# Decoder kernel: rebalancing the final expert-row combine across the scalar, Pool and vector engines, with the self-attention key-gather counter folded into another semaphore

A Trainium2 kernel in raw Bass, reviewed for correctness before it was run.

## The reference

~~~python
import numpy as np
import jax
import jax.numpy as jnp
def _softmax(x, axis=-1):
    return jax.nn.softmax(x, axis=axis)
def _gelu(x):
    return jax.nn.gelu(x, approximate=True)
def _silu(x):
    return jax.nn.silu(x)
def _sigmoid(x):
    return jax.nn.sigmoid(x)
def _layernorm(x, axis=-1, eps=1e-05):
    m = jnp.mean(x, axis=axis, keepdims=True)
    v = jnp.var(x, axis=axis, keepdims=True)
    return (x - m) / jnp.sqrt(v + eps)
def _scatter_add(tgt, idx, src, axis=0):
    return tgt.at[idx].add(src)
def _segment_sum(src, seg, n):
    return jax.ops.segment_sum(src, seg, n)
kernel_name = 'mk_decoder_preln_d1_seqx_r8_fce97c'
def setup_inputs(seed: int=0):
    np.random.seed(seed)
    _w = jnp.asarray
    def _rec_inputs():
        import jax
        import jax.numpy as jnp
        _rk = jax.random.key(seed)
        x = -0.0003929 + 0.9999 * jax.random.normal(jax.random.fold_in(_rk, 1), (16, 256, 128), jnp.float32)
        _lenS = 256 - jax.random.randint(jax.random.fold_in(_rk, 7), (16,), 0, max(1, 256 // 4) + 1, jnp.int32)
        _lenS2 = 64 - jax.random.randint(jax.random.fold_in(_rk, 8), (16,), 0, max(1, 64 // 4) + 1, jnp.int32)
        _ctx_768P = jax.random.normal(jax.random.fold_in(_rk, 11), (16, 16, 96), jnp.float32)
        _ctx_768c = jax.random.dirichlet(jax.random.fold_in(_rk, 511), 0.3 * jnp.ones((16,), jnp.float32), (16, 64))
        _ctx_768t = jnp.einsum('bsk,bkd->bsd', _ctx_768c, _ctx_768P)
        _ctx_768t = _ctx_768t * jax.lax.rsqrt(jnp.mean(jnp.square(_ctx_768t)) + 1e-12) * 0.953939
        ctx_768 = -0.00055796 + 0.999787 * (_ctx_768t + 0.3 * jax.random.normal(jax.random.fold_in(_rk, 611), (16, 64, 96), jnp.float32))
        return (x, ctx_768)
    x, ctx_768 = _rec_inputs()
    def _L0_attn_setup():
        import jax, jax.numpy as jnp
        import numpy as np
        import math
        EMBED_DIM = 128
        NUM_HEADS = 16
        HEAD_DIM = EMBED_DIM // NUM_HEADS
        BLOCK_SIZE = 64
        N_GLOBAL = 8
        def _sparse_mask(seq_len: int) -> jnp.ndarray:
            idx = jnp.arange(seq_len)
            block_id = idx // BLOCK_SIZE
            local = block_id[:, None] == block_id[None, :]
            gp = np.linspace(0, seq_len - 1, min(N_GLOBAL, seq_len)).astype(np.int64)
            is_global = jnp.zeros((seq_len,), dtype=bool).at[jnp.asarray(gp)].set(True)
            return local | is_global[:, None] | is_global[None, :]
        key = jax.random.key(seed)
        ks = jax.random.split(key, 9)
        E = EMBED_DIM
        s = 0.02
        return {'x': jax.random.normal(ks[0], (1, 512, E), dtype=jnp.float32), 'Wq': jax.random.normal(ks[1], (E, E), dtype=jnp.float32) * s, 'bq': jnp.zeros((E,), dtype=jnp.float32), 'Wk': jax.random.normal(ks[2], (E, E), dtype=jnp.float32) * s, 'bk': jnp.zeros((E,), dtype=jnp.float32), 'Wv': jax.random.normal(ks[3], (E, E), dtype=jnp.float32) * s, 'bv': jnp.zeros((E,), dtype=jnp.float32), 'Wo': jax.random.normal(ks[4], (E, E), dtype=jnp.float32) * s, 'bo': jnp.zeros((E,), dtype=jnp.float32)}
    _L0_attn_all = _L0_attn_setup()
    _L0_attn_in = {k: v for k, v in _L0_attn_all.items() if k in ('Wq', 'bq', 'Wk', 'bk', 'Wv', 'bv', 'Wo', 'bo')}
    del _L0_attn_all
    def _L0_xattn_setup():
        import jax, jax.numpy as jnp
        import numpy as np
        IMAGE_DIM = 128
        TEXT_DIM = 96
        NUM_HEADS = 16
        HEAD_DIM = IMAGE_DIM // NUM_HEADS
        key = jax.random.key(seed)
        ks = jax.random.split(key, 14)
        B, N, M = (4, 512, 64)
        s_img = 1.0 / np.sqrt(IMAGE_DIM)
        s_txt = 1.0 / np.sqrt(TEXT_DIM)
        s_ff = 1.0 / np.sqrt(2 * IMAGE_DIM)
        return {'x': jax.random.normal(ks[0], (B, N, IMAGE_DIM), jnp.float32), 'y': jax.random.normal(ks[1], (B, M, TEXT_DIM), jnp.float32), 'Wq': jax.random.normal(ks[2], (IMAGE_DIM, IMAGE_DIM), jnp.float32) * s_img, 'bq': jax.random.normal(ks[3], (IMAGE_DIM,), jnp.float32) * s_img, 'Wk': jax.random.normal(ks[4], (TEXT_DIM, IMAGE_DIM), jnp.float32) * s_txt, 'bk': jax.random.normal(ks[5], (IMAGE_DIM,), jnp.float32) * s_txt, 'Wv': jax.random.normal(ks[6], (TEXT_DIM, IMAGE_DIM), jnp.float32) * s_txt, 'bv': jax.random.normal(ks[7], (IMAGE_DIM,), jnp.float32) * s_txt, 'W1': jax.random.normal(ks[8], (IMAGE_DIM, 2 * IMAGE_DIM), jnp.float32) * s_img, 'b1': jax.random.normal(ks[9], (2 * IMAGE_DIM,), jnp.float32) * s_img, 'W2': jax.random.normal(ks[10], (2 * IMAGE_DIM, IMAGE_DIM), jnp.float32) * s_ff, 'b2': jax.random.normal(ks[11], (IMAGE_DIM,), jnp.float32) * s_ff}
    _L0_xattn_all = _L0_xattn_setup()
    _L0_xattn_in = {k: v for k, v in _L0_xattn_all.items() if k in ('Wq', 'bq', 'Wk', 'bk', 'Wv', 'bv', 'W1', 'b1', 'W2', 'b2')}
    del _L0_xattn_all
    def _L0_ffn_setup():
        import jax, jax.numpy as jnp
        import numpy as np
        D_MODEL = 128
        N_EXPERTS = 16
        TOP_K = 2
        EXPERT_DIM = 128
        SHARED_DIM = 256
        B, T = (2, 128)
        key = jax.random.key(seed)
        ks = jax.random.split(key, 7)
        std = 0.02
        return {'x': jax.random.normal(ks[0], (B, T, D_MODEL), dtype=jnp.float32), 'router_w': jax.random.normal(ks[1], (N_EXPERTS, D_MODEL), dtype=jnp.float32) * std, 'gate_up_w': jax.random.normal(ks[2], (N_EXPERTS, D_MODEL, 2 * EXPERT_DIM), dtype=jnp.float32) * std, 'down_w': jax.random.normal(ks[3], (N_EXPERTS, EXPERT_DIM, D_MODEL), dtype=jnp.float32) * std, 'shared_gate_w': jax.random.normal(ks[4], (SHARED_DIM, D_MODEL), dtype=jnp.float32) * std, 'shared_up_w': jax.random.normal(ks[5], (SHARED_DIM, D_MODEL), dtype=jnp.float32) * std, 'shared_down_w': jax.random.normal(ks[6], (D_MODEL, SHARED_DIM), dtype=jnp.float32) * std}
    _L0_ffn_all = _L0_ffn_setup()
    _L0_ffn_in = {k: v for k, v in _L0_ffn_all.items() if k in ('router_w', 'gate_up_w', 'down_w', 'shared_gate_w', 'shared_up_w', 'shared_down_w')}
    del _L0_ffn_all
    return {'x': x, 'ctx_768': ctx_768, 'L0_attn_Wq': _L0_attn_in['Wq'], 'L0_attn_bq': _L0_attn_in['bq'], 'L0_attn_Wk': _L0_attn_in['Wk'], 'L0_attn_bk': _L0_attn_in['bk'], 'L0_attn_Wv': _L0_attn_in['Wv'], 'L0_attn_bv': _L0_attn_in['bv'], 'L0_attn_Wo': _L0_attn_in['Wo'], 'L0_attn_bo': _L0_attn_in['bo'], 'L0_xattn_Wq': _L0_xattn_in['Wq'], 'L0_xattn_bq': _L0_xattn_in['bq'], 'L0_xattn_Wk': _L0_xattn_in['Wk'], 'L0_xattn_bk': _L0_xattn_in['bk'], 'L0_xattn_Wv': _L0_xattn_in['Wv'], 'L0_xattn_bv': _L0_xattn_in['bv'], 'L0_xattn_W1': _L0_xattn_in['W1'], 'L0_xattn_b1': _L0_xattn_in['b1'], 'L0_xattn_W2': _L0_xattn_in['W2'], 'L0_xattn_b2': _L0_xattn_in['b2'], 'L0_ffn_router_w': _L0_ffn_in['router_w'], 'L0_ffn_gate_up_w': _L0_ffn_in['gate_up_w'], 'L0_ffn_down_w': _L0_ffn_in['down_w'], 'L0_ffn_shared_gate_w': _L0_ffn_in['shared_gate_w'], 'L0_ffn_shared_up_w': _L0_ffn_in['shared_up_w'], 'L0_ffn_shared_down_w': _L0_ffn_in['shared_down_w']}
def reference(x, ctx_768, L0_attn_Wq, L0_attn_bq, L0_attn_Wk, L0_attn_bk, L0_attn_Wv, L0_attn_bv, L0_attn_Wo, L0_attn_bo, L0_xattn_Wq, L0_xattn_bq, L0_xattn_Wk, L0_xattn_bk, L0_xattn_Wv, L0_xattn_bv, L0_xattn_W1, L0_xattn_b1, L0_xattn_W2, L0_xattn_b2, L0_ffn_router_w, L0_ffn_gate_up_w, L0_ffn_down_w, L0_ffn_shared_gate_w, L0_ffn_shared_up_w, L0_ffn_shared_down_w):
    import jax
    import jax.numpy as jnp
    def _L0_attn_ref(x, Wq, bq, Wk, bk, Wv, bv, Wo, bo):
        import jax, jax.numpy as jnp
        import numpy as np
        import math
        EMBED_DIM = 128
        NUM_HEADS = 16
        HEAD_DIM = EMBED_DIM // NUM_HEADS
        BLOCK_SIZE = 64
        N_GLOBAL = 8
        def _sparse_mask(seq_len: int) -> jnp.ndarray:
            idx = jnp.arange(seq_len)
            block_id = idx // BLOCK_SIZE
            local = block_id[:, None] == block_id[None, :]
            gp = np.linspace(0, seq_len - 1, min(N_GLOBAL, seq_len)).astype(np.int64)
            is_global = jnp.zeros((seq_len,), dtype=bool).at[jnp.asarray(gp)].set(True)
            return local | is_global[:, None] | is_global[None, :]
        B, S, E = x.shape
        H, D = (NUM_HEADS, HEAD_DIM)
        mask = _sparse_mask(S)
        def split_heads(y):
            return y.reshape(B, S, H, D).transpose(0, 2, 1, 3)
        q = split_heads(x @ Wq + bq)
        k = split_heads(x @ Wk + bk)
        v = split_heads(x @ Wv + bv)
        scale = math.sqrt(D)
        scores = jnp.einsum('bhqd,bhkd->bhqk', q, k) / scale
        scores = jnp.where(mask[None, None], scores, -jnp.inf)
        attn = jax.nn.softmax(scores, axis=-1)
        out = jnp.einsum('bhqk,bhkd->bhqd', attn, v)
        out = out.transpose(0, 2, 1, 3).reshape(B, S, E)
        return out @ Wo + bo
    def _L0_xattn_ref(x, y, Wq, bq, Wk, bk, Wv, bv, W1, b1, W2, b2):
        import jax, jax.numpy as jnp
        import numpy as np
        IMAGE_DIM = 128
        TEXT_DIM = 96
        NUM_HEADS = 16
        HEAD_DIM = IMAGE_DIM // NUM_HEADS
        B, N, _ = x.shape
        M = y.shape[1]
        q = (x @ Wq + bq).reshape(B, N, NUM_HEADS, HEAD_DIM)
        k = (y @ Wk + bk).reshape(B, M, NUM_HEADS, HEAD_DIM)
        v = (y @ Wv + bv).reshape(B, M, NUM_HEADS, HEAD_DIM)
        scale = 1.0 / np.sqrt(HEAD_DIM)
        scores = jnp.einsum('bnhd,bmhd->bhnm', q, k) * scale
        attn = jax.nn.softmax(scores, axis=-1)
        out = jnp.einsum('bhnm,bmhd->bnhd', attn, v).reshape(B, N, IMAGE_DIM)
        h = jax.nn.relu(out @ W1 + b1)
        return h @ W2 + b2
    def _L0_ffn_ref(x, router_w, gate_up_w, down_w, shared_gate_w, shared_up_w, shared_down_w):
        import jax, jax.numpy as jnp
        import numpy as np
        D_MODEL = 128
        N_EXPERTS = 16
        TOP_K = 2
        EXPERT_DIM = 128
        SHARED_DIM = 256
        B, T = (2, 128)
        Bb, Tt, C = x.shape
        N = Bb * Tt
        E = gate_up_w.shape[0]
        logits = jnp.einsum('btc,ec->bte', x, router_w)
        top_vals, top_idx = jax.lax.top_k(logits, TOP_K)
        gates = jax.nn.sigmoid(top_vals)
        xf = x.reshape(N, C)
        sel = top_idx.reshape(N, TOP_K)
        gw = gates.reshape(N, TOP_K)
        w_full = jnp.zeros((N, E), dtype=x.dtype).at[jnp.arange(N)[:, None], sel].add(gw)
        gu = jnp.einsum('nc,ech->neh', xf, gate_up_w)
        gate, up = jnp.split(gu, 2, axis=-1)
        h = jax.nn.silu(gate) * up
        out_all = jnp.einsum('neh,ehc->nec', h, down_w)
        moe = jnp.einsum('ne,nec->nc', w_full, out_all).reshape(Bb, Tt, C)
        sg = jnp.einsum('btc,sc->bts', x, shared_gate_w)
        su = jnp.einsum('btc,sc->bts', x, shared_up_w)
        shared = jnp.einsum('bts,cs->btc', jax.nn.silu(sg) * su, shared_down_w)
        return moe + shared
    x = x + _L0_attn_ref(_layernorm(x, axis=-1), L0_attn_Wq, L0_attn_bq, L0_attn_Wk, L0_attn_bk, L0_attn_Wv, L0_attn_bv, L0_attn_Wo, L0_attn_bo)
    x = x + _L0_xattn_ref(_layernorm(x, axis=-1), ctx_768, L0_xattn_Wq, L0_xattn_bq, L0_xattn_Wk, L0_xattn_bk, L0_xattn_Wv, L0_xattn_bv, L0_xattn_W1, L0_xattn_b1, L0_xattn_W2, L0_xattn_b2)
    x = x + _L0_ffn_ref(_layernorm(x, axis=-1), L0_ffn_router_w, L0_ffn_gate_up_w, L0_ffn_down_w, L0_ffn_shared_gate_w, L0_ffn_shared_up_w, L0_ffn_shared_down_w)
    return x
_drawn_inputs = setup_inputs
def setup_inputs(seed=0):
    import zlib
    import numpy as np
    out = dict(_drawn_inputs(seed))
    spreads = {'L0_attn_bq': (0.0, 0.8),
     'L0_attn_bk': (0.0, 0.8),
     'L0_attn_bv': (0.0, 0.404),
     'L0_attn_bo': (0.0, 0.1)}
    factors = {'L0_attn_Wq': 8.0,
     'L0_attn_Wk': 8.0,
     'L0_attn_Wv': 8.0,
     'L0_attn_Wo': 3.001,
     'L0_xattn_bq': 3.824,
     'L0_xattn_bk': 8.0,
     'L0_ffn_router_w': 8.0,
     'L0_ffn_gate_up_w': 8.0,
     'L0_ffn_down_w': 8.0,
     'L0_ffn_shared_gate_w': 7.387,
     'L0_ffn_shared_up_w': 7.381,
     'L0_ffn_shared_down_w': 7.344}
    for name, (base, spread) in spreads.items():
        noise = np.random.default_rng([zlib.crc32(name.encode()), seed]).standard_normal(out[name].shape)
        drawn = base * np.exp(spread * noise) if base else spread * noise
        out[name] = jnp.asarray(drawn.astype(out[name].dtype))
    for name, factor in factors.items():
        out[name] = (out[name] * factor).astype(out[name].dtype)
    return out
~~~

## The kernel before

This version passed the check below.

Parts that the change does not touch are left out, as marked.

~~~python
import numpy as np
import concourse.bass as bass
from concourse import mybir
from contextlib import ExitStack
F32 = mybir.dt.float32
BF16 = mybir.dt.bfloat16
I32 = mybir.dt.int32
U32 = mybir.dt.uint32
ACT = mybir.ActivationFunctionType
ALU = mybir.AluOpType
AX = mybir.AxisListType
B, S, E = 16, 256, 128
M, EC = 64, 96
H, D = 16, 8
BLOCK, NGLOB = 64, 8
NB = S // BLOCK
PAIRS = H // 2
NT = B * S // 128
NE, TOPK, ED, SD = 16, 2, 128, 256
CAP = B * S + 128
TILES = B * S * TOPK // 128 + NE
ROWS = B * S * TOPK
SLOT = E + 16
RING, BACK = 16, 8
HELD = 16
KEPT = 8
EPS = 1e-5
SCALE = 1.0 / float(np.sqrt(D))
GLOBALS = [int(g) for g in np.linspace(0, S - 1, NGLOB)]
RUNS = [(GLOBALS[0], 1, 1, 0), (GLOBALS[1], GLOBALS[3] - GLOBALS[1], 4, 1), (GLOBALS[2], GLOBALS[4] - GLOBALS[2], 3, 5)]
G_ORDER = [a + s * i for a, s, c, _ in RUNS for i in range(c)]
assert sorted(G_ORDER) == GLOBALS
KEY_RUNS = [(f % BLOCK * NB + f // BLOCK, s % BLOCK * NB + s // BLOCK, c, a) for f, s, c, a in RUNS]
assert [k + s * i for k, s, c, _ in KEY_RUNS for i in range(c)] == [g % BLOCK * NB + g // BLOCK for g in G_ORDER]
Q_PART = (0, 0, 0, 1, 1, 2)
K_PART = (0, 1, 2, 0, 1, 0)
NP = len(Q_PART)
KROWS = 2 * NP * D
SHIFT = KROWS
STEP_PAIRS = ((0, 2), (4, 6), (1, 3), (5, 7))
def constant_columns():
# ... lines 42 to 56 left out
    c["experts"] = np.concatenate([np.tile(e, (128, 1)), np.tile(e * CAP, (128, 1)), p[:, None]], axis=1)
# ... lines 58 to 67 left out
def decoder(nc, t, out, phases="ABC"):
    ctx = ExitStack()
    with ctx:
        def sb(name, shape, dt=F32):
            return ctx.enter_context(nc.sbuf_tensor(name, shape, dt))
        class Sems:
            def __init__(self, prefix):
                self.prefix, self.made = prefix, {}
            def __call__(self, name):
                if name not in self.made:
                    self.made[name] = ctx.enter_context(nc.semaphore(self.prefix + name))
# ... lines 79 to 86 left out
        X = sb("x_rows", [128, NT, E])
# ... lines 88 to 166 left out
        topi = sb("topi", [128, 2, 8], U32)
        topf = sb("topf", [128, 2, TOPK])
        onehot = sb("onehot", [128, NT, TOPK, NE])
        both = sb("both", [128, 2, NE], BF16)
        counts = sb("counts", [128, 3, NE])
        rowpos = sb("rowpos", [128, 2, NE])
        slots = sb("slots", [128, 2 * TOPK])
        picked = sb("picked", [128, 2, TOPK, NE])
        sloti = [sb(f"sloti{i}", [128, 2 * TOPK], I32) for i in range(3)]
        used = [sb(f"used{i}", [128, NE]) for i in range(2)]
        plan = sb("plan", [128, 6, NE])
# ... lines 178 to 180 left out
        tile_row = sb("tile_row", [1, 2, 128], I32)
        gate = sb("gate", [128, NT * TOPK])
        late = cvbd_all[:, :, :, :].rearrange("p b j c -> p (b j c)")
        own = [sb(f"xt{i}", [128, SLOT]) for i in range(24)]
# ... lines 185 to 194 left out
        ring_space = [qs[0][:, :, :].rearrange("p j q -> p (j q)"), qs[1][:, :, :].rearrange("p j q -> p (j q)"),
                      kbd[1][:, :, :, :, :].rearrange("p j a k n -> p (j a k n)")]
        yrow = [ring_space[min(i // 2, 2)][:, 1024 * (i - 2 * min(i // 2, 2)):1024 * (i - 2 * min(i // 2, 2)) + 1024].bitcast(F32)
                .rearrange("p (k c) -> p k c", c=E) for i in range(BACK)]
        CV_BANKS = (6, 4, 5, 7)
        PS = [ctx.enter_context(nc.psum_tensor(f"ps{i}", [128, 512], F32)) for i in range(8)]
        A0, A1, MISC = PS[0], PS[1], PS[7]
        P1, P2, OD = PS[2:4], PS[4:6], PS[6]
        ATT_SPREAD = MISC[:, 256:256 + S]
        TT, GU, YT = PS[0:2], PS[2:4], (PS[4], PS[7])
        SHARED_IN, SHARED_OUT = PS[5:7], PS[5]
        ck_scr = nc.dram_tensor("ck_scr", (NP, 2 * D, PAIRS, 2 * B * M), BF16, kind="Internal").ap()
        xs = nc.dram_tensor("expert_in", (NE * CAP + NE * 128, SLOT), F32, kind="Internal").ap()
        ys = nc.dram_tensor("expert_out", (ROWS + 2 * NE * 128, E), F32, kind="Internal").ap()
        ROLLED = ()
        EARLY = 2
        FIRST_PIECE = 4
        TURNS = RING // 2
        ALONE = (3, 8, 13)
        STEPS = TILES // 2
        LATE = B // 2 - 1
        PIECE_STEPS = [FIRST_PIECE + 5 * k // 2 for k in range(3 * (LATE - EARLY))]
        assert PIECE_STEPS[-1] == STEPS - 1
        def piece(s):
            if s not in PIECE_STEPS:
                return 0, None
            k = PIECE_STEPS.index(s)
            return EARLY + k // 3, k % 3
        def step_loop(eng, step, most, before=None, mixed=None):
            def turn(i):
                if before:
                    before(i)
                for q in range(TURNS):
                    step(TURNS * i + q, i, q)
# ... lines 229 to 241 left out
        def due(m):
            return not isinstance(m, int) or 0 <= m < STEPS
        def loop(eng, body, alone=2):
            written = alone if eng.engine in ROLLED else B - 2
# ... lines 246 to 253 left out
        AHEAD, BEHIND = 3, 1
# ... lines 255 to 264 left out
        def has(x):
            return not isinstance(x, int) or 0 <= x < B
        def numbers(eng, where, most):
            return nc.values_load_multi_w_load_instructions(where, engines=[eng.engine], min_val=0, max_val=most,
                                                            skip_runtime_bounds_check_because="the plan keeps them in range")[1]
        CROSS = "B" in phases
        def routed(b):
            return "C" in phases and (not isinstance(b, int) or 0 <= b < B)
        def wait_apart(eng, *waits):
            held = [(sem, v if isinstance(v, int) else eng.to_reg(v)) for sem, v in waits]
            eng.wait_ge(w_("began"), 1)
            for sem, v in held:
                at_least(eng, sem, v)
        PLANNED = 14
        GOT = {True: 16 * 3 * NP, False: 16 * NP}
        def sent_back(q):
            return (e_(f"out{q}"), 0) if q < KEPT - 3 else (r_(f"sent{q + 3 - KEPT}"), 64 * len(range(q + 3 - KEPT, B, 3)))
        block = ctx.enter_context(nc.Block())
        @block.sync
        def _(sp):
            def load(dst, src, sem="weights", **how):
                sp.dma_start(dst, src, **how).then_inc(w_(sem), 16)
            xv = t["x"].rearrange("b (u p) c -> p (b u) c", p=128)
            load(X[:, 0:2, :], xv[:, 0:2, :], "x_first")
            vec = lambda name: t[name].rearrange("(p o) -> p o", o=1)
            of_rows = lambda name: t[name].rearrange("(j r) -> r j", j=PAIRS)
            load(constants[:, :], t["constants"])
            load(w_raw[:, 0, :], t["L0_attn_Wq"])
            load(w_raw[:, 1, :], t["L0_attn_Wk"])
            load(cols[:, 0:1], of_rows("L0_attn_bq"), allow_slow_non_contiguous=True)
            load(cols[:, 1:2], of_rows("L0_attn_bk"), allow_slow_non_contiguous=True)
# ... lines 296 to 371 left out
            def tiles_in(s, i, q):
# ... lines 373 to 380 left out
                for j in range(2):
                    sp.dma_start(xt[2 * (s % HELD) + j], xs[bass.ds(first[2 * q + j], 128), :]).then_inc(e_(f"in{q % 4}"), 16)
            step_loop(sp, tiles_in, 0, load_first)
            def rows_back(b):
                got, base = (g_(f"got{b % 4}"), 0) if b % BACK < 4 else (e_(f"in{b % 4}"), 16 * (TILES // 4))
                sp.dma_start(yrow[b % BACK][:, :, :].rearrange("p (u k) c -> p u (k c)", k=TOPK),
                             ys[512 * b:512 * (b + 1), :].rearrange("(u p k) c -> p u (k c)", p=128, k=TOPK)).then_inc(got, 16)
            for q in range(KEPT):
                sent, base = sent_back(q)
# ... lines 390 to 392 left out
            for b in range(B):
                sp.wait_ge(g_("x_out"), b + 1)
                if b + BACK < B:
                    rows_back(b + BACK)
                sp.dma_start(ov[:, 2 * b:2 * b + 2, :], X[:, 2 * b:2 * b + 2, :]).then_inc(w_("stored"), 16)
            sp.wait_ge(w_("stored"), 16 * B)
        @block.gpsimd
        def _(pool):
            g = nc.gpsimd
            def rstd_of(s, b, mv=mv, veps=veps, rstd=rstd):
                wait_apart(pool, (s("aggr"), 2 * b + 2), (s("norm"), 2 * b))
                g.tensor_scalar(veps[:, :], mv[:, :, 1], EPS, None, ALU.add).then_inc(s("veps"), 1)
                pool.wait_ge(s("veps"), b + 1)
                g.tensor_tensor(rstd[:, :], veps[:, :], minus_half[:, :], ALU.pow).then_inc(s("rstd"), 1)
            g.memset(minus_half[:, :], -0.5).then_inc(w_("began"), 1)
            g.memset(cvbd_all[:, :, :, :], 0.0).then_inc(w_("zeroed"), 1)
            rstd_of(s_, 0)
            pool.wait_ge(w_("weights"), 16 * W_LOADS)
            def order(i, w):
                n = w.shape[0]
# ... lines 413 to 418 left out
            def add_bias(s, b, bias):
                pool.wait_ge(s("norm"), 2 * b + 2)
                g.tensor_tensor(X[:, bass.ds(2 * b, 2), :], X[:, bass.ds(2 * b, 2), :],
                                bias.unsqueeze(1).to_broadcast([128, 2, E]), ALU.add).then_inc(s("x_biased"), 1)
            def self_global_columns(b):
                wait_apart(pool, (s_("xnT"), b + 1), (s_("vg_ps"), b))
                for first, step, n, to in RUNS:
                    last = g.tensor_copy(xg[:, :, to:to + n],
                                         xnT[:, first:first + step * (n - 1) + 1:step].unsqueeze(1).to_broadcast([128, H, n]))
                last.then_inc(s_("xg"), 1)
            def self_global_heads(b, p):
                pool.wait_ge(s_("qk32"), 2 * b + 2)
                for dst, at, runs in ((kg, S, KEY_RUNS), (qg, 0, RUNS)):
                    for first, step, n, to in runs:
                        src = qk[p][:, at + first:at + first + step * (n - 1) + 1:step]
                        last = g.tensor_tensor(dst[p][:, :, to:to + n], src.unsqueeze(1).to_broadcast([128, H, n]),
                                               head_of_row[:, :].unsqueeze(2).to_broadcast([128, H, n]), ALU.mult)
                    last.then_inc(s_("kgqg"), 1)
            def self_global_keys(b, p):
                pool.wait_ge(s_("got"), GOT[True] * b + GOT[True])
                at_least(pool, s_("gk_ps"), b)
                for first, step, n, to in KEY_RUNS:
                    last = g.tensor_copy(kbg_slots[0:KROWS, :, 1, :].rearrange("p j (a g) -> p j a g", a=2)[:, :, :, to:to + n],
                                         kbd[p][0:KROWS, :, :, :, :].rearrange("p j a k n -> p j a (k n)")[:, :, :, first:first + step * (n - 1) + 1:step])
                last.then_inc(s_("kbg"), 1)
            def lay_out_later_stages(b):
                pool.wait_ge(s_("kgqg"), 2 * b + 4)
                for p in range(2):
                    last = g.tensor_copy(ckbd[p][SHIFT:128, :, :, :], shift_pair.to_broadcast([32, PAIRS, 2, M]))
                last.then_inc(w_("set"), 1)
                pool.wait_ge(w_("set"), 1)
                g.tensor_copy(aheadb[:, :], ahead[:, :]).then_inc(w_("set"), 1)
                g.memset(zero_rows[:, :], 0.0).then_inc(w_("set"), 1)
                pool.wait_ge(w_("set"), 3)
                g.tensor_copy(zero_rows[:, E:E + 2 * NE].bitcast(I32), row_of[:, NT * TOPK:]).then_inc(w_("set"), 1)
                g.tensor_copy(used[0][:, :], experts[:, NE:2 * NE]).then_inc(w_("set"), 1)
            def self_body(b, p):
                if has(b):
                    self_global_keys(b, p)
                if has(b + 1):
                    self_global_heads(b + 1, 1 - p)
                if 9 <= b < 12:
# ... lines 461 to 467 left out
                if b == 0:
                    pool.wait_ge(s_("x_biased"), 2)
                    lay_out_later_stages(b)
                if has(b + 2):
                    self_global_columns(b + 2)
                if has(b):
                    pool.wait_ge(s_("gexp"), b + 1)
                    v = probs_g[:, :].rearrange("p (n q) -> p n q", n=NB)
                    g.tensor_tensor(v, v, outside[:, :].unsqueeze(2).to_broadcast([128, NB, BLOCK]), ALU.mult).then_inc(s_("gmasked"), 1)
            pool.wait_ge(w_("later"), 16 * W_LATER)
            order(3, cwk)
            self_global_columns(0)
            rstd_of(s_, 1)
            order(2, cwq)
            self_global_heads(0, 0)
            pool.wait_ge(w_("bo_"), 1)
            add_bias(s_, 0, bo_[:, :])
            rstd_of(s_, 2)
            self_global_columns(1)
            pool.wait_ge(s_("xg"), 2)
            self_loop(pool, self_body)
            pool.wait_ge(w_("set"), 8)
            if "B" in phases:
                def send(b, n):
                    if n == 0:
                        wait_apart(pool, (r_("slot"), b + 1), (r_("named"), b + 1), (r_("twin"), b + 1))
                    pool.indirect_dma_start(xs, bass.IndirectOffsetOnAxis(sloti[b % 3][:, n:n + 1], 0),
                                            xn3[b % 3][:, n // TOPK, n % TOPK, :], None).then_inc(r_(f"sent{b % 3}"), 16)
                def route_slots(b, p, between=lambda: None):
                    pool.wait_ge(r_("counts"), b + 1)
                    g.tensor_tensor(rowpos[:, :, :], counts[:, 0:2, :],
                                    used[p][:, :].unsqueeze(1).to_broadcast([128, 2, NE]), ALU.add).then_inc(r_("rowpos"), 1)
                    g.tensor_tensor(used[1 - p][:, :], counts[:, 2, :], used[p][:, :], ALU.add).then_inc(r_("rowpos"), 1)
                    wait_apart(pool, (r_("rowpos"), 2 * b + 2), (r_("onehot"), 2 * b + 2))
                    g.tensor_tensor(picked[:, :, :, :], onehot[:, bass.ds(2 * b, 2), :, :],
                                    rowpos[:, :, :].unsqueeze(2).to_broadcast([128, 2, TOPK, NE]), ALU.mult).then_inc(r_("picked"), 1)
                    between()
                    pool.wait_ge(r_("picked"), b + 1)
                    cells = picked[:, :, :, :].rearrange("p u k e -> p (u k) e")
                    for i, n in enumerate((8, 4, 2, 1)):
                        to = cells[:, :, 0:n] if n > 1 else slots[:, :].unsqueeze(2)
                        g.tensor_tensor(to, cells[:, :, 0:n], cells[:, :, n:2 * n], ALU.add).then_inc(r_("slotf"), 1)
                        pool.wait_ge(r_("slotf"), 4 * b + i + 1)
                    at_least(pool, r_(f"sent{b % 3}"), 64 * (b // 3))
                    g.tensor_copy(sloti[b % 3][:, :], slots[:, :]).then_inc(r_("slot"), 1)
                def cross_body(b):
# ... lines 514 to 528 left out
                send(B - 3, 0)
                rstd_of(r_, B - 1, mv3, veps3, rstd3)
                for n in range(1, 2 * TOPK):
                    send(B - 3, n)
                for b in (B - 2, B - 1):
                    for n in range(2 * TOPK):
                        send(b, n)
            if "C" in phases:
                def rows_out(s, i, q):
                    wait_apart(pool, (e_("y"), s + 1))
                    for j in range(1 if s == STEPS - 1 else 2):
                        p = 2 * (s % HELD) + j
                        pool.indirect_dma_start(ys, bass.IndirectOffsetOnAxis(xt[p][:, E:E + 1].bitcast(I32), 0),
                                                ey[s % KEPT][:, j, :], None).then_inc(sent_back(s % KEPT)[0], 16)
                step_loop(pool, rows_out, 0)
        @block.vector
        def _(dve):
            v = nc.vector
            def context_biases():
                dve.wait_ge(w_("setup_ps"), 2)
                v.tensor_tensor(bo_[:, :], MISC[:, 0:E], rows[:, 0, :], ALU.add).then_inc(w_("bo_"), 1)
                v.tensor_tensor(cb1_[:, :], MISC[:, E:E + 2], cols[:, 6:8], ALU.add).then_inc(w_("bo_"), 1)
            def context_part(i):
                half = slice(B // 2 * (i % 2), B // 2 * (i % 2) + B // 2)
                if i == 0:
                    dve.wait_ge(w_("ck32"), 4)
                    v.tensor_copy(ckpart[:, 0], ck32).then_inc(w_("ckpart"), 1)
                elif i in (1, 2):
                    dve.wait_ge(w_("ckpart"), 1)
                    v.tensor_tensor(ckres[:, half], ck32[:, half], ckpart[:, 0, half], ALU.subtract).then_inc(w_("ckres"), 1)
                elif i == 3:
# ... lines 560 to 656 left out
            def self_end(b):
                dve.wait_ge(s_("wo_ps"), b + 1)
                dve.wait_ge(s_("x_biased"), b + 1)
                xb = X[:, bass.ds(2 * b, 2), :]
                v.tensor_tensor(xb, A0[:, 0:2 * E].rearrange("p (u c) -> p u c", u=2), xb, ALU.add).then_inc(s_("x_new"), 1)
            def cross_arrived(b):
                dve.wait_ge(s_("x_new"), b + 1)
# ... lines 664 to 792 left out
            if "B" in phases:
# ... lines 794 to 797 left out
                def shared_end(u, bank):
                    dve.wait_ge(h_("y_ps"), u + 1)
                    xu = X[:, bass.ds(4 * u, 4), :]
                    v.tensor_tensor(xu, bank[:, :].rearrange("p (t c) -> p t c", t=4), xu, ALU.add).then_inc(h_("x"), 1)
                def cross_reciprocal(b):
                    dve.wait_ge(c_("od"), 2 * b + 2)
# ... lines 804 to 809 left out
                def cross_end(b):
                    dve.wait_ge(c_("y_ps"), b + 1)
                    xb = X[:, bass.ds(2 * b, 2), :]
                    v.tensor_tensor(xb, A0[:, 0:2 * E].rearrange("p (u c) -> p u c", u=2), xb, ALU.add).then_inc(c_("x_new"), 1)
                number = experts[:, 0:NE]
                def route_normalise(b):
# ... lines 816 to 822 left out
                def route_pick(b):
# ... lines 824 to 829 left out
                    dve.wait_ge(r_("topi"), 2 * b + 2)
                    v.tensor_copy(topf[:, :, :], topi[:, :, 0:TOPK]).then_inc(r_("topf"), 1)
                def route_marks(b):
                    dve.wait_ge(r_("topf"), b + 1)
                    for u in range(2):
                        v.tensor_tensor(onehot[:, bass.ds(2 * b + u, 1), :, :].squeeze(1), number.unsqueeze(1).to_broadcast([128, TOPK, NE]),
                                        topf[:, u, :].unsqueeze(2).to_broadcast([128, TOPK, NE]), ALU.is_equal).then_inc(r_("onehot"), 1)
                    dve.wait_ge(r_("onehot"), 2 * b + 2)
                    oh = onehot[:, bass.ds(2 * b, 2), :, :]
                    v.tensor_tensor(both[:, :, :], oh[:, :, 0, :], oh[:, :, 1, :], ALU.add).then_inc(r_("both"), 1)
                def cross_body(b):
                    if has(b - 1):
# ... lines 842 to 872 left out
                def route_slots(b, p):
# ... lines 874 to 876 left out
                    v.tensor_tensor(rowpos[:, :, :], counts[:, 0:2, :],
                                    used[p][:, :].unsqueeze(1).to_broadcast([128, 2, NE]), ALU.add).then_inc(r_("rowpos"), 1)
                    v.tensor_tensor(used[1 - p][:, :], counts[:, 2, :], used[p][:, :], ALU.add).then_inc(r_("rowpos"), 1)
                    wait_apart(dve, (r_("rowpos"), 2 * b + 2), (r_("onehot"), 2 * b + 2))
                    v.tensor_tensor(picked[:, :, :, :], onehot[:, bass.ds(2 * b, 2), :, :],
                                    rowpos[:, :, :].unsqueeze(2).to_broadcast([128, 2, TOPK, NE]), ALU.mult).then_inc(r_("picked"), 1)
                    dve.wait_ge(r_(f"sent{b % 3}"), 64 * (b // 3))
                    dve.wait_ge(r_("picked"), b + 1)
                    v.tensor_reduce(slots[:, :], picked[:, :, :, :].rearrange("p u k e -> p (u k) e"), AX.X, ALU.add).then_inc(r_("slotf"), 1)
                    dve.wait_ge(r_("slotf"), 4 * (B - 3) + b - (B - 3) + 1)
                    v.tensor_copy(sloti[b % 3][:, :], slots[:, :]).then_inc(r_("slot"), 1)
# ... lines 888 to 907 left out
            if "C" in phases:
# ... lines 909 to 914 left out
                COUNT, TL, CUM, MET, AHEAD, ONE = range(6)
# ... lines 916 to 923 left out
                then(v.tensor_tensor(plan[:, COUNT, :], end[:, :], experts[:, NE:2 * NE], ALU.subtract))
                then(v.tensor_scalar(plani[:, 0, :], plan[:, COUNT, :], 127.0, None, ALU.add))
                then(v.tensor_scalar(plani[:, 1, :], plani[:, 0, :], 7, None, ALU.arith_shift_right))
                then(v.tensor_copy(plan[:, TL, :], plani[:, 1, :]))
                then(v.memset(plan[:, ONE, :], 1.0))
                then(v.tensor_tensor_scan(plan[:, CUM, :], plan[:, ONE, :], plan[:, TL, :], 0.0, ALU.mult, ALU.add))
                then(v.tensor_scalar(plan[:, MET, :], plan[:, CUM, :], experts[:, 2 * NE:2 * NE + 1], None, ALU.is_le))
                then(v.tensor_tensor(plan[:, AHEAD, :], plan[:, MET, :], plan[:, TL, :], ALU.mult))
                then(v.tensor_reduce(tile_of[:, 0:1], plan[:, MET, :], AX.X, ALU.add))
                then(v.tensor_reduce(tile_of[:, 1:2], plan[:, AHEAD, :], AX.X, ALU.add))
                then(v.tensor_tensor(tile_of[:, 2:3], experts[:, 2 * NE:2 * NE + 1], tile_of[:, 1:2], ALU.subtract))
                then(v.tensor_scalar(tile_of[:, 2:3], tile_of[:, 2:3], 128.0, None, ALU.mult))
                then(v.scalar_tensor_tensor(tile_of[:, 2:3], tile_of[:, 0:1], float(CAP), tile_of[:, 2:3], ALU.mult, ALU.add))
                then(v.tensor_scalar(tile_of[:, 2:3], tile_of[:, 2:3], float(NE * CAP + 128 * (NE - 1)), None, ALU.min))
                assert step[0] == PLANNED
# ... lines 939 to 945 left out
                def gated(m, p):
                    dve.wait_ge(e_("silu"), m + 1)
                    at_least(dve, e_("tt_ps"), m + 2 if not isinstance(m, int) or m > 1 else 0)
                    up = GU[p][:, :].rearrange("p (j h) -> p j h", j=2)[:, :, ED:2 * ED]
                    v.tensor_tensor(eh[p][:, :, :], up, sg[p][:, :, :], ALU.mult).then_inc(e_("h"), 1)
# ... lines 951 to 958 left out
                        gated(s - 1, (q + 1) % 2)
                    if due(s - 4):
                        evict(s - 4)
                step_loop(dve, step, 4, None, mixed)
                shared_end(LATE - 1, SHARED_OUT)
                for c in range(2):
                    shared_gated(LATE, c, SHARED_IN[1])
                def combine(b):
                    xb = X[:, 2 * b:2 * b + 2, :]
                    y = yrow[b % BACK][:, :, :].rearrange("p (u k) c -> p u k c", k=TOPK)
                    if b in ALONE:
                        got, base = (g_(f"got{b % 4}"), 0) if b % BACK < 4 else (e_(f"in{b % 4}"), 16 * (TILES // 4))
                        dve.wait_ge(got, base + 16 * (b // BACK + 1))
                        for k in range(TOPK):
                            if k:
                                dve.wait_ge(g_("first"), b + 2 + ALONE.index(b))
                            for u in range(2):
                                last = v.scalar_tensor_tensor(xb[:, u, :], y[:, u, k, :], gate[:, 4 * b + 2 * u + k:4 * b + 2 * u + k + 1],
                                                              xb[:, u, :], ALU.mult, ALU.add)
                                if not k:
                                    last.then_inc(g_("first"), 1)
                        last.then_inc(g_("x_out"), 1)
                        return
                    dve.wait_ge(g_("scaled"), 2 * TOPK * (b + 1 - sum(a < b for a in ALONE)))
                    v.tensor_tensor(xb, xb, y[:, :, 0, :], ALU.add).then_inc(g_("first"), 1)
                    dve.wait_ge(g_("first"), b + 1 + sum(a < b for a in ALONE))
                    v.tensor_tensor(xb, xb, y[:, :, 1, :], ALU.add).then_inc(g_("x_out"), 1)
                dve.wait_ge(g_("gate_exp"), 1)
                v.tensor_scalar(gate[:, :], gate[:, :], 1.0, None, ALU.add).then_inc(r_("plan"), 1)
                dve.wait_ge(r_("plan"), PLANNED + 3)
                v.reciprocal(gate[:, :], gate[:, :]).then_inc(r_("plan"), 1)
                dve.wait_ge(h_("x"), LATE)
                for b in range(B):
                    if b == 2:
                        shared_end(LATE, SHARED_OUT)
                    if b == 2 * LATE:
                        dve.wait_ge(h_("x"), LATE + 1)
                    combine(b)
        @block.scalar
        def _(act):
            a_ = nc.scalar
            def context_loads():
# ... lines 1001 to 1022 left out
                for i in range(4):
                    act.wait_ge(w_("setup_ps"), 4 + i + 1)
                    value_cells(a_, cvbd_all[:, 4 * i:4 * i + 4, :, :], PS[CV_BANKS[i]], w_("cv"))
            def context_rest():
                act.wait_ge(w_("setup_ps"), 9)
                a_.copy(rwT[:, :], PS[6][:, 384:384 + NE]).then_inc(w_("turned"), 1)
                for i in range(2):
                    a_.copy(shT[:, 3 * i:3 * i + 3, :], PS[(6, 4)[i]][:, 0:384].rearrange("p (i c) -> p i c", i=3)).then_inc(w_("turned"), 1)
            def self_columns(b):
                act.wait_ge(s_("xT_ps"), b + 1)
                at_least(act, s_("values_ps"), b)
                at_least(act, s_("xg"), b)
                a_.copy(xnT[:, :], A0[:, 0:S]).then_inc(s_("xnT"), 1)
            def self_first_part(b, p):
                act.wait_ge(s_("qk_ps"), 2 * b + 2)
                at_least(act, s_("kgqg"), 2 * b - 2)
                a_.activation(qk[p][:, 0:S], A0[:, 0:S], ACT.Identity, bias=cols[:, 0:1]).then_inc(s_("qk32"), 1)
                a_.activation(qk[p][:, S:2 * S].rearrange("p (k n) -> p n k", n=NB), A0[:, S:2 * S].rearrange("p (n k) -> p n k", n=NB),
                              ACT.Identity, bias=cols[:, 1:2]).then_inc(s_("qk32"), 1)
                act.wait_ge(s_("qk32"), 2 * b + 2)
                at_least(act, s_("got"), GOT[True] * b)
                a_.copy(part[:, 0, :], qk[p][:, :]).then_inc(s_("part"), 1)
            def queries_regrouped(b, p, k):
                if k == 0:
                    at_least(act, s_("gk_ps"), b - 1)
                act.wait_ge(s_("part"), 3 * b + k + 1)
                for i in range(NP):
                    if Q_PART[i] == k:
                        act.dma_start(qs[p][16 * i:16 * i + 16, :, :], part[:, k, 0:S]).then_inc(s_("got"), 16)
            def self_second_part(b, p):
                act.wait_ge(s_("res"), b + 1)
# ... lines 1054 to 1232 left out
            if "C" in phases:
# ... lines 1234 to 1239 left out
                act.wait_ge(r_("both"), B)
                a_.activation(gate[:, :].rearrange("p (t k) -> p t k", k=TOPK), top8[:, :, 0:TOPK], ACT.Exp, scale=-1.0).then_inc(g_("gate_exp"), 1)
                shared_silu(1, 0, P1[0])
                shared_silu(1, 1, P2[0])
# ... lines 1244 to 1264 left out
                for c in range(2):
                    shared_silu(LATE, c, SHARED_IN[0])
                def scaled(b):
                    got, base = (g_(f"got{b % 4}"), 0) if b % BACK < 4 else (e_(f"in{b % 4}"), 16 * (TILES // 4))
                    act.wait_ge(got, base + 16 * (b // BACK + 1))
                    for i in range(2 * TOPK):
                        y = yrow[b % BACK][:, i:i + 1, :].squeeze(1)
                        a_.activation(y, y, ACT.Copy, scale=gate[:, 4 * b + i:4 * b + i + 1]).then_inc(g_("scaled"), 1)
                act.wait_ge(r_("plan"), PLANNED + 4)
                for b in range(B):
# ... lines 1275 to 1277 left out
        def _(pe):
# ... lines 1279 to 1333 left out
                mm(A1[:, 0:E], xg[:, :, :].rearrange("p h g -> p (h g)"), wv[:, :], start=True, stop=True).then_inc(s_("vg_ps"), 1)
            def self_scores(b, p, u, half):
                if u == 0:
                    pe.wait_ge(s_("got"), GOT[True] * b + GOT[True])
                    at_least(pe, s_("mT") if half else s_("nmax"), (3 * (b - 1) + 1 if half else 4 * b))
                else:
                    pe.wait_ge(s_("nmax"), 4 * b + half + 1)
                for j in range(4):
                    for i in range(2):
                        n = 2 * u + i
                        last = mm(P1[half][64 * i:64 * i + 64, j * 128:(j + 1) * 128],
                                  qs[p][0:KROWS, 4 * half + j, n * BLOCK:(n + 1) * BLOCK],
                                  kbd[p][0:KROWS, 4 * half + j, :, :, n], start=True, stop=True)
                last.then_inc(s_("scores"), 1)
            def self_global_scores(b, p):
                pe.wait_ge(s_("kgqg"), 2 * b + 2)
                at_least(pe, s_("probs"), 4 * (b - 1))
                for u in range(2):
                    last = mm(P2[1][:, u * 128:(u + 1) * 128], qk[p][:, u * 128:(u + 1) * 128],
                              kg[p][:, :, :].rearrange("p h g -> p (h g)"), start=True, stop=True)
                last.then_inc(s_("scores_g"), 1)
            def turn_shift(s, b):
                pe.wait_ge(*((s_("nmaxg"), 2 * b + 2) if s is s_ else (c_("nmax"), 4 * b + 4)))
                for u in range(2):
                    last = tr(P1[1][:, :].bitcast(BF16)[SHIFT:128, u * 128:(u + 1) * 128],
                              mparts[:, u, :, :].rearrange("p i h -> p (i h)"), identb[:, :])
                last.then_inc(s("mT_ps"), 1)
            def weigh(s, b, p, half, values, blocks):
                pe.wait_ge(s("probs"), 4 * b + 2 * half + 2)
                w = S // blocks
                steps = [(2 * i + jj, STEP_PAIRS[i][jj]) for i in (2 * half, 2 * half + 1) for jj in range(2)]
# ... lines 1365 to 1405 left out
                mm(A0[:, 0:S], cwq[:, :], xnT[:, :], start=True, stop=True).then_inc(c_("q_ps"), 1)
            def pair(b, p, i):
                pe.wait_ge(s_("mT"), 3 * b + (2 if i < 2 else 3))
                if i == 0:
                    at_least(pe, s_("gexp"), b)
                if i == 1 and has(b + 1):
                    pe.wait_ge(s_("nmaxg"), 2 * b + 3)
                if i > 1:
                    pe.wait_ge(s_("probs"), 4 * b + i - 1)
                for jj, j in enumerate(STEP_PAIRS[i]):
                    for n in range(NB):
                        last = mm(P2[i % 2][:, jj * S + n * BLOCK:jj * S + (n + 1) * BLOCK],
                                  kbd[p][:, j, :, :, n].rearrange("r a k -> r (a k)"), qs[p][:, j, n * BLOCK:(n + 1) * BLOCK], start=True, stop=True)
                last.then_inc(s_("pair"), 1)
            def global_queries(b, p):
                pe.wait_ge(s_("kgqg"), 2 * b + 2)
                at_least(pe, s_("gtmp"), b)
                mm(MISC[:, 0:S], qg[p][:, :, :].rearrange("p h g -> p (h g)"), qk[p][:, S:2 * S], start=True, stop=True).then_inc(s_("gq_ps"), 1)
            def global_keys(b, p):
                pe.wait_ge(s_("probs"), 4 * b + 3)
                pe.wait_ge(s_("kbg"), b + 1)
                for odd in range(2):
                    for j in range(odd, PAIRS, 2):
                        rows = 32 * (j // 2)
                        at = 32 * j + (0 if odd else 16)
                        last = mm(P2[0][rows:rows + 32, 0:S], kbg[:, at:at + 32], qs[p][:, j, :], start=not odd, stop=bool(odd),
                                  skip_group_check=True)
                last.then_inc(s_("gk_ps"), 1)
            def global_query_turn(b):
                pe.wait_ge(s_("gq_norm"), b + 1)
                for u in range(2):
                    last = tr(MISC[:, u * 128:(u + 1) * 128], pgq[:, u * 128:(u + 1) * 128], ident[:, :])
                last.then_inc(s_("gq_T"), 1)
            def global_query_out(b, p):
                pe.wait_ge(s_("pgqT"), b + 1)
                for u in range(2):
# ... lines 1442 to 1741 left out
W_LOADS, W_LATER = 6, 19
# ... lines 1743 to 1750 left out
_INS = ["x", "ctx_768", "L0_attn_Wq", "L0_attn_bq", "L0_attn_Wk", "L0_attn_bk", "L0_attn_Wv", "L0_attn_bv",
# ... lines 1752 to 1754 left out
def kernel(**inputs):
# ... lines 1756 to 1761 left out
    for name, a in {**given, **shape_constants()}.items():
        arrays[f"in_{name}"] = a
        args[name] = nc.dram_tensor(f"in_{name}", a.shape, mybir.dt.from_np(a.dtype), kind="ExternalInput").ap()
    out = nc.dram_tensor("out_0", (B, S, E), F32, kind="ExternalOutput").ap()
# ... lines 1766 to 1769 left out
~~~

## The change

The last stage adds two gated expert rows to each residual tile. This version moves the sum of the two scaled rows to the Pool engine, which is idle by then, so the vector engine does one add per paired batch instead of two dependent ones. Six batches, `ALONE = (0, 1, 4, 7, 10, 13)`, are done wholly on the vector engine with fused multiply-adds, so it starts on batches 0 and 1 while the scalar and Pool engines prepare batch 2. The `kbg` counter is merged into `kgqg` with the new helper `headed(b)`, which offsets the semaphore that `paired` adds.

~~~diff
--- before.py
+++ after.py
@@ -209,9 +209,11 @@
         ROLLED = ()
         EARLY = 2
         FIRST_PIECE = 4
         TURNS = RING // 2
-        ALONE = (3, 8, 13)
+        ALONE = (0, 1, 4, 7, 10, 13)
+        def paired(b):
+            return b + 1 - sum(a <= b for a in ALONE)
         STEPS = TILES // 2
         LATE = B // 2 - 1
         PIECE_STEPS = [FIRST_PIECE + 5 * k // 2 for k in range(3 * (LATE - EARLY))]
         assert PIECE_STEPS[-1] == STEPS - 1
@@ -276,8 +278,10 @@
             for sem, v in held:
                 at_least(eng, sem, v)
         PLANNED = 14
         GOT = {True: 16 * 3 * NP, False: 16 * NP}
+        def headed(b):
+            return 3 * b + 2
         def sent_back(q):
             return (e_(f"out{q}"), 0) if q < KEPT - 3 else (r_(f"sent{q + 3 - KEPT}"), 64 * len(range(q + 3 - KEPT, B, 3)))
         block = ctx.enter_context(nc.Block())
         @block.sync
@@ -439,11 +443,11 @@
                 at_least(pool, s_("gk_ps"), b)
                 for first, step, n, to in KEY_RUNS:
                     last = g.tensor_copy(kbg_slots[0:KROWS, :, 1, :].rearrange("p j (a g) -> p j a g", a=2)[:, :, :, to:to + n],
                                          kbd[p][0:KROWS, :, :, :, :].rearrange("p j a k n -> p j a (k n)")[:, :, :, first:first + step * (n - 1) + 1:step])
-                last.then_inc(s_("kbg"), 1)
+                last.then_inc(s_("kgqg"), 1)
             def lay_out_later_stages(b):
-                pool.wait_ge(s_("kgqg"), 2 * b + 4)
+                pool.wait_ge(s_("kgqg"), headed(b + 1))
                 for p in range(2):
                     last = g.tensor_copy(ckbd[p][SHIFT:128, :, :, :], shift_pair.to_broadcast([32, PAIRS, 2, M]))
                 last.then_inc(w_("set"), 1)
                 pool.wait_ge(w_("set"), 1)
@@ -540,8 +544,15 @@
                         p = 2 * (s % HELD) + j
                         pool.indirect_dma_start(ys, bass.IndirectOffsetOnAxis(xt[p][:, E:E + 1].bitcast(I32), 0),
                                                 ey[s % KEPT][:, j, :], None).then_inc(sent_back(s % KEPT)[0], 16)
                 step_loop(pool, rows_out, 0)
+                def paired_rows(b):
+                    y = yrow[b % BACK][:, :, :].rearrange("p (u k) c -> p u k c", k=TOPK)
+                    pool.wait_ge(g_("scaled"), 2 * TOPK * paired(b))
+                    g.tensor_tensor(y[:, :, 0, :], y[:, :, 0, :], y[:, :, 1, :], ALU.add).then_inc(g_("paired"), 1)
+                for b in range(B):
+                    if b not in ALONE:
+                        paired_rows(b)
         @block.vector
         def _(dve):
             v = nc.vector
             def context_biases():
@@ -970,20 +981,18 @@
                         got, base = (g_(f"got{b % 4}"), 0) if b % BACK < 4 else (e_(f"in{b % 4}"), 16 * (TILES // 4))
                         dve.wait_ge(got, base + 16 * (b // BACK + 1))
                         for k in range(TOPK):
                             if k:
-                                dve.wait_ge(g_("first"), b + 2 + ALONE.index(b))
+                                dve.wait_ge(g_("first"), 2 * ALONE.index(b) + 2)
                             for u in range(2):
                                 last = v.scalar_tensor_tensor(xb[:, u, :], y[:, u, k, :], gate[:, 4 * b + 2 * u + k:4 * b + 2 * u + k + 1],
                                                               xb[:, u, :], ALU.mult, ALU.add)
                                 if not k:
                                     last.then_inc(g_("first"), 1)
                         last.then_inc(g_("x_out"), 1)
                         return
-                    dve.wait_ge(g_("scaled"), 2 * TOPK * (b + 1 - sum(a < b for a in ALONE)))
-                    v.tensor_tensor(xb, xb, y[:, :, 0, :], ALU.add).then_inc(g_("first"), 1)
-                    dve.wait_ge(g_("first"), b + 1 + sum(a < b for a in ALONE))
-                    v.tensor_tensor(xb, xb, y[:, :, 1, :], ALU.add).then_inc(g_("x_out"), 1)
+                    dve.wait_ge(g_("paired"), paired(b))
+                    v.tensor_tensor(xb, xb, y[:, :, 0, :], ALU.add).then_inc(g_("x_out"), 1)
                 dve.wait_ge(g_("gate_exp"), 1)
                 v.tensor_scalar(gate[:, :], gate[:, :], 1.0, None, ALU.add).then_inc(r_("plan"), 1)
                 dve.wait_ge(r_("plan"), PLANNED + 3)
                 v.reciprocal(gate[:, :], gate[:, :]).then_inc(r_("plan"), 1)
@@ -1034,9 +1043,9 @@
                 at_least(act, s_("xg"), b)
                 a_.copy(xnT[:, :], A0[:, 0:S]).then_inc(s_("xnT"), 1)
             def self_first_part(b, p):
                 act.wait_ge(s_("qk_ps"), 2 * b + 2)
-                at_least(act, s_("kgqg"), 2 * b - 2)
+                at_least(act, s_("kgqg"), headed(b - 2))
                 a_.activation(qk[p][:, 0:S], A0[:, 0:S], ACT.Identity, bias=cols[:, 0:1]).then_inc(s_("qk32"), 1)
                 a_.activation(qk[p][:, S:2 * S].rearrange("p (k n) -> p n k", n=NB), A0[:, S:2 * S].rearrange("p (n k) -> p n k", n=NB),
                               ACT.Identity, bias=cols[:, 1:2]).then_inc(s_("qk32"), 1)
                 act.wait_ge(s_("qk32"), 2 * b + 2)
@@ -1345,9 +1354,9 @@
                                   qs[p][0:KROWS, 4 * half + j, n * BLOCK:(n + 1) * BLOCK],
                                   kbd[p][0:KROWS, 4 * half + j, :, :, n], start=True, stop=True)
                 last.then_inc(s_("scores"), 1)
             def self_global_scores(b, p):
-                pe.wait_ge(s_("kgqg"), 2 * b + 2)
+                pe.wait_ge(s_("kgqg"), headed(b))
                 at_least(pe, s_("probs"), 4 * (b - 1))
                 for u in range(2):
                     last = mm(P2[1][:, u * 128:(u + 1) * 128], qk[p][:, u * 128:(u + 1) * 128],
                               kg[p][:, :, :].rearrange("p h g -> p (h g)"), start=True, stop=True)
@@ -1417,14 +1426,14 @@
                         last = mm(P2[i % 2][:, jj * S + n * BLOCK:jj * S + (n + 1) * BLOCK],
                                   kbd[p][:, j, :, :, n].rearrange("r a k -> r (a k)"), qs[p][:, j, n * BLOCK:(n + 1) * BLOCK], start=True, stop=True)
                 last.then_inc(s_("pair"), 1)
             def global_queries(b, p):
-                pe.wait_ge(s_("kgqg"), 2 * b + 2)
+                pe.wait_ge(s_("kgqg"), headed(b))
                 at_least(pe, s_("gtmp"), b)
                 mm(MISC[:, 0:S], qg[p][:, :, :].rearrange("p h g -> p (h g)"), qk[p][:, S:2 * S], start=True, stop=True).then_inc(s_("gq_ps"), 1)
             def global_keys(b, p):
                 pe.wait_ge(s_("probs"), 4 * b + 3)
-                pe.wait_ge(s_("kbg"), b + 1)
+                pe.wait_ge(s_("kgqg"), headed(b) + 1)
                 for odd in range(2):
                     for j in range(odd, PAIRS, 2):
                         rows = 32 * (j // 2)
                         at = 32 * j + (0 if odd else 16)
~~~

## The check

The check is the build for the chip, then a run in the instruction-level simulator with its race detector on. The run must end, and the outputs must be finite and agree with the reference within bounds. The ways it can end:

A. it passes
B. a data race: two accesses to the same memory (SBUF, PSUM or DRAM) that nothing orders, a PSUM bank conflict among them
C. a semaphore race: a wait that different increments can meet, or an increment or clear that is not ordered with a wait and can change what the wait sees
D. deadlock or hang: instructions wait on each other for ever, whether the build finds the cycle, the simulator stops, or the run times out
E. NaN or inf turns up in an output or on the way
F. wrong values: finite, but they differ from the reference by more than the check allows
G. a read of memory that was never written or still holds another tile's data, or an access out of bounds
H. the build refuses the kernel: no space, an operand or instruction that the hardware rules do not allow, or a check of the builder such as low-precision accumulation
I. the chip stops the program with an error

## The review, before the run

**Merged `kgqg` counter.** Only Pool increments it. `self_global_heads(0, 0)` gives 2, then each `self_body(b)` adds 1 in `self_global_keys(b)` and 2 in `self_global_heads(b + 1)`. After heads(b) the count is 3b+2, which is `headed(b)`; after keys(b) it is 3b+3, which is `headed(b) + 1`.
- `lay_out_later_stages(0)` waits for 5 = 2+1+2, all issued before it on Pool.
- The last `global_keys` waits for 48 = 32+16, the total.
- `headed(b - 2)` is -4 and -1 for b = 0, 1. `at_least` already received -2 and -4 elsewhere, so negatives are safe.
- Pool's program order is unchanged, so there is no new cycle. A `kbg` or old-count `kgqg` wait in code not shown would break this, but that is unlikely.

**Pairing counts.** The batches outside `ALONE` are 2, 3, 5, 6, 8, 9, 11, 12, 14, 15, and `paired(b)` gives 1 to 10 over them. Scalar adds 4 to `scaled` per such batch, so `2 * TOPK * paired(b)` is exact. Pool adds 1 to `paired`, and DVE waits for the same number. `first` now grows by 2 per alone batch, so `2 * ALONE.index(b) + 2` is right. `x_out` still rises once per batch, in order.

**`yrow` reuse.** The chain is DMA → `got`/`in` → scalar → `scaled` → Pool in-place add → `paired` → DVE → `x_out` → `rows_back(b + BACK)`. Alone batches go DMA → DVE → `x_out`. Every reader finishes before the reload. The in-place Pool add uses identical fp32 SBUF views for output and first input.

**`X`.** `dve.wait_ge(h_("x"), LATE)` covers earlier shared additions, and the wait at b = 14 covers `shared_end(LATE)`. One add per paired batch removes the old dependency between the two adds.

**`gate`, the place to trust least.** DVE writes it in `v.reciprocal(gate[:, :], gate[:, :]).then_inc(r_("plan"), 1)`, which takes `plan` to `PLANNED + 4` = 18. Scalar reads it after `act.wait_ge(r_("plan"), PLANNED + 4)`. The alone branch reads it on DVE as the `[128, 1]` scalar of `scalar_tensor_tensor`, and that branch has no `plan` wait.

Before the change batch 0 was paired. DVE first waited for `scaled` ≥ 4, which scalar could only produce after seeing `plan` ≥ 18. By batch 3, the first alone batch, the reciprocal was therefore known complete through scalar.

Now batch 0 is alone and comes straight after the reciprocal. The waits in between are:
- `dve.wait_ge(h_("x"), LATE)`: its seventh increment comes from `shared_end(LATE - 1)`, issued before the reciprocal.
- `dve.wait_ge(got, base + 16 * (b // BACK + 1))`, i.e. `got0` ≥ 16: a load issued by SP once the expert rows are stored, with no visible dependence on `gate`.

The wait for `PLANNED + 3` covers the preceding add of 1.0, not the reciprocal. The first `scaled`-derived wait on DVE comes at batch 2.

Program order does not close this. The Trainium skill's VectorE page (VectorE: DVE Perf Modes) says the drain between DVE instructions does not make a same-engine read-after-write safe, and gives a `[P,1]` scalar operand as a measured stale read. The kernel follows that rule elsewhere: it waits on its own `plan` before the reciprocal, on `first` between the two k passes, and on `onehot` before `both`. A detector that needs those waits should report this pair. The simulated values may well be right, but the accesses remain unordered.

**Numerics.** Only the order of the additions changes, so rounding is negligible. No new uninitialised read, PSUM use or illegal operand appears.

Chances: A 14%, B 77%, C 2%, D 3%, E 0.5%, F 1%, G 1%, H 1%, I 0.5%.
Forecast: B

## The result

The version failed with a data race.

~~~text
RaceCondition: Single-core race (core 0)
READ(gate) without proper synchronization with prior op WRITE(gate) which is DVE instruction #1176, but this READ is only synchronized with DVE instructions through #1175.
Prior Instruction I-5489 : DVE Reciprocal wait:S[route_plan]>=17 out=[dt.float32@gate_set:[[64, 128], [1, 64]]] in=[dt.float32@gate_set:[[64, 128], [1, 64]]]  update:S[route_plan]++1
Current Instruction I-5492 : DVE TensorScalarPtr wait:S[gather_got0]>=16 out=[dt.float32@x_rows_set:[[4096, 128], [1, 128]]] in=[dt.float32@qs0_set:[[1024, 128], [1, 128]], dt.float32@gate_set:[[64, 128], [1, 1]], dt.float32@x_rows_set:[[4096, 128], [1, 128]]] op0=AluOpType.mult reverse0=False op1=AluOpType.add reverse1=False apply_transpose=False is_tensor_scalar_addr=False is_scalar_tensor_tensor=True is_tensor_tensor_scan=False negate_second_output=False  update:S[gather_first]++1
~~~

## The repair

A later version passed the same check. Against the failing version:

~~~diff
--- before.py
+++ after.py
@@ -990,18 +990,19 @@
                                     last.then_inc(g_("first"), 1)
                         last.then_inc(g_("x_out"), 1)
                         return
                     dve.wait_ge(g_("paired"), paired(b))
                     v.tensor_tensor(xb, xb, y[:, :, 0, :], ALU.add).then_inc(g_("x_out"), 1)
                 dve.wait_ge(g_("gate_exp"), 1)
                 v.tensor_scalar(gate[:, :], gate[:, :], 1.0, None, ALU.add).then_inc(r_("plan"), 1)
                 dve.wait_ge(r_("plan"), PLANNED + 3)
                 v.reciprocal(gate[:, :], gate[:, :]).then_inc(r_("plan"), 1)
+                dve.wait_ge(r_("plan"), PLANNED + 4)
                 dve.wait_ge(h_("x"), LATE)
                 for b in range(B):
                     if b == 2:
                         shared_end(LATE, SHARED_OUT)
                     if b == 2 * LATE:
                         dve.wait_ge(h_("x"), LATE + 1)
                     combine(b)
         @block.scalar
         def _(act):
~~~

## Why

The fault is a read of `gate` on the vector engine that no wait orders behind the write of `gate` on the same engine.

The write is `v.reciprocal(gate[:, :], gate[:, :]).then_inc(r_("plan"), 1)`. It starts after `dve.wait_ge(r_("plan"), PLANNED + 3)`, which is 14 + 3 = 17. The message shows the same wait on the prior instruction: `wait:S[route_plan]>=17`. When it finishes, the count becomes 18.

The read is in the alone branch of `combine`: `v.scalar_tensor_tensor(xb[:, u, :], y[:, u, k, :], gate[:, 4 * b + 2 * u + k:4 * b + 2 * u + k + 1], ...)`. The message gives it as `wait:S[gather_got0]>=16` with `update:S[gather_first]++1`. `got0` belongs to batches with b % 4 = 0 and b % 8 < 4, that is b = 0 and b = 8. The threshold `16 * (b // BACK + 1)` is 16 for b = 0 and 32 for b = 8, so this is batch 0. The increment of `first` means k = 0. The arrival wait sits on the first instruction after it, so u = 0 and the column read is 0.

Between write and read the engine waits only for `h_("x")` and `got0`. The seventh `h_("x")` increment comes from `shared_end(LATE - 1)`, which precedes the reciprocal. `got0` counts a load issued by SP, and no line shown makes that load depend on `gate`. The detector agrees: the read is "only synchronized with DVE instructions through #1175", while the reciprocal is #1176. Covering #1175 fits the wait for 17, which covers the add of 1.0 just before, although the tool does not name #1175.

The edit exposed this through `ALONE = (0, 1, 4, 7, 10, 13)`. With the old `ALONE = (3, 8, 13)`, batch 0 was paired and the vector engine waited for `scaled` ≥ 4. The scalar engine makes those increments after `act.wait_ge(r_("plan"), PLANNED + 4)`, so the reciprocal was known complete through that detour. The first alone batch, 3, came later and was covered. In the new order batches 0 and 1 come before any wait that descends from `scaled`; the first is `dve.wait_ge(g_("paired"), paired(b))` at b = 2.

The repair adds one line after the reciprocal: `dve.wait_ge(r_("plan"), PLANNED + 4)`. The reciprocal is already issued when the engine waits for 18, so the wait cannot block its own producer. It is the threshold the scalar engine already uses before reading `gate`. It orders the completed write before every later read of `gate` on the vector engine, batch 1 included. That is a cure, because it waits for the write itself.

The repair touches nothing else, and that version passed. The new Pool add `paired_rows`, the counts in `paired(b)`, the new `first` threshold, and the merge of `kbg` into `kgqg` with `headed(b)` have nothing to do with the failure. Keeping batches 0 and 1 paired should also restore the old cover (not run).

The message names only the first pair. It does not settle whether batch 1 would have been reported as well, nor whether the simulated values were wrong.

## On a chip

It could do harm: the skill's VectorE page (VectorE: DVE Perf Modes) reports that without a semaphore a `[P,1]` statistic from `tensor_reduce` is read stale as the next op's scalar operand, and that the drain between operations does not prevent it. A stale read here would take 1 + exp(−x) as the gate instead of its reciprocal. Nothing shown tells whether the `got0` wait would last long enough to hide it, and the page's measurement is not of a reciprocal.

## The review in hindsight

The review forecast B and named both instructions of the reported pair. The deciding step was to list every wait between the reciprocal and `combine(0)`, and to ask of each whether it descends from the reciprocal: "The first `scaled`-derived wait on DVE comes at batch 2."

It also explained why the earlier version passed, by following `plan` ≥ 18 through the scalar engine into `scaled` ≥ 4. That separates the real fault from the unrelated edits. Its remark that the `PLANNED + 3` wait covers the add but not the reciprocal fits the tool's boundary between #1175 and #1176.

Its clearance of the merged `kgqg` counter and of the pairing counts is borne out, since the passing version keeps them unchanged.

## What to carry to other kernels

When a change reorders which loop trips take which branch, list the waits the first trips used to pass and check what else those waits ordered. A write may have been protected only by a detour through another engine, and a new first trip can skip it.
Program order on one engine is not enough for a read-after-write: give an operand written just before a loop its own completion wait before the first read on that engine.
